# A change to a kernel

A Trainium2 kernel in raw Bass. Each change is traced through the code before it is run; then its result is given, and at the end why.

## The inputs

The reference program's inputs, by name, type and shape:

~~~text
x: float32 [2, 1024, 256]
ctx_1024: float32 [2, 77, 256]
mask_BxS2_bf1: bool [2, 77]
mask_Bx1x1xS2_ik0: int32 [2, 1, 1, 77]
L0_attn_Wq: float32 [256, 256]
L0_attn_Wk: float32 [256, 256]
L0_attn_Wv: float32 [256, 256]
L0_attn_Wo: float32 [256, 256]
L0_attn_W_down_kv: float32 [256, 64]
L0_attn_W_up_k: float32 [64, 256]
L0_attn_W_up_v: float32 [64, 256]
L0_xattn_Wq: float32 [256, 256]
L0_xattn_bq: float32 [256]
L0_xattn_Wk: float32 [256, 256]
L0_xattn_bk: float32 [256]
L0_xattn_Wv: float32 [256, 256]
L0_xattn_bv: float32 [256]
L0_xattn_Wo: float32 [256, 256]
L0_xattn_bo: float32 [256]
L0_ffn_w1: float32 [1024, 256]
L0_ffn_b1: float32 [1024]
L0_ffn_w2: float32 [256, 1024]
L0_ffn_b2: float32 [256]
L1_attn_Wq: float32 [256, 256]
L1_attn_bq: float32 [256]
L1_attn_Wk: float32 [256, 256]
L1_attn_bk: float32 [256]
L1_attn_Wv: float32 [256, 256]
L1_attn_bv: float32 [256]
L1_attn_Wo: float32 [256, 256]
L1_attn_bo: float32 [256]
L1_attn_random_matrix: float32 [16, 64]
L1_xattn_Wq: float32 [256, 256]
L1_xattn_bq: float32 [256]
L1_xattn_Wk: float32 [256, 256]
L1_xattn_bk: float32 [256]
L1_xattn_Wv: float32 [256, 256]
L1_xattn_bv: float32 [256]
L1_xattn_Wo: float32 [256, 256]
L1_xattn_bo: float32 [256]
L1_ffn_Wg: float32 [256, 8]
L1_ffn_bg: float32 [8]
L1_ffn_W1: float32 [8, 256, 1024]
L1_ffn_b1: float32 [8, 1024]
L1_ffn_W2: float32 [8, 1024, 256]
L1_ffn_b2: float32 [8, 256]
~~~

## The kernel

This version passes the check below. Parts that the changes do not touch are left out, as marked.

~~~python
from contextlib import ExitStack
import numpy as np
import concourse.bass as bass
from concourse import mybir
F32 = mybir.dt.float32
BF16 = mybir.dt.bfloat16
U32 = mybir.dt.uint32
I32 = mybir.dt.int32
ALU = mybir.AluOpType
ACT = mybir.ActivationFunctionType
AX = mybir.AxisListType.X
P = 128
B, S, D, H = 2, 1024, 256, 16
HD = D // H
T = B * S
KD = D // P
HP = P // HD
NT = T // P
TPG = 4
NG = NT // TPG
G = TPG * P
QT = S // P
C = 77
L = 64
F = 1024
FT = F // P
# ... lines 27 to 33 stand in the diff
DECAY = 0.01 * 0.01
ROUND = 1.5 * 2.0 ** 23
def wait(eng, sem, value):
    if isinstance(value, int) and value <= 0:
        return
    eng.wait_ge(sem, value)
class Steps:
    def __init__(self, eng, sem, start=0):
        self.eng, self.sem, self.n = eng, sem, start
# ... lines 43 to 45 left out
    def wait(self):
        self.eng.wait_ge(self.sem, self.n)
class Core:
    def __init__(self, nc):
        self.nc, self.block = nc, 0
        self.sems, self.zeroed = [], []
    def sb(self, ctx, name, shape, dt=F32):
        return ctx.enter_context(self.nc.sbuf_tensor(f"{name}_sb", list(shape), dt))
    def sem(self, name):
        self.sems.append(self.nc.alloc_semaphore(name=f"b{self.block}_{name}"))
        return self.sems[-1]
    def next_block(self):
        for s in self.zeroed:
            self.nc.release_semaphore(s)
        for s in self.sems:
            self.nc.gpsimd.sem_clear(s)
        self.sems, self.zeroed = [], self.sems
        self.block += 1
# ... lines 64 to 71 left out
    def wait(self, eng):
        eng.wait_ge(self.done, 16 * len(self.copies))
def clear_slots(k, pool, zeros_set):
    pool.memset(k.zeros[:, :], 0.0).then_inc(zeros_set, 1)
    pool.wait_ge(zeros_set, 1)
    pool.dma_start(k.slots_x.rearrange("(t p) n -> p t n", p=P),
                   k.zeros[:, :].unsqueeze(1).to_broadcast([P, SLOT_TILES, SLOT])).then_inc(k.slots_zeroed, 16)
# ... lines 79 to 81 left out
def load_tokens(k, d):
    nc = k.nc
    k.next_block()
    x_in, small_in = [k.sem(f"x_in{g}") for g in range(NG)], k.sem("small_in")
    with nc.Block() as block:
        @block.sync
        def _(sp):
            for g in range(NG):
                b, q = divmod(g * TPG, QT)
                sp.dma_start(k.x[:, g * TPG:(g + 1) * TPG, :],
                             d["x"][b, q * P:(q + TPG) * P, :].rearrange("(t p) n -> p t n", p=P)).then_inc(x_in[g], 16)
            sp.dma_start(k.ident[:, :], d["c_ident"]).then_inc(small_in, 16)
            sp.dma_start(k.hmask[:, :], d["c_hmask"]).then_inc(small_in, 16)
            sp.wait_ge(small_in, 2 * 16)
        @block.vector
        def _(dve):
            for t in range(NT):
                if t % TPG == 0:
                    dve.wait_ge(x_in[t // TPG], 16)
                dve.bn_stats(k.stats[:, t, :], k.x[:, t, :])
    k.stats_known = True
def normalise(k, loads, keep=None):
    nc = k.nc
    k.next_block()
    dve_own, var_ready, std_ready = k.sem("dve_own"), k.sem("var_ready"), k.sem("std_ready")
    xn_ready, turned, xt_done, loaded = k.sem("xn_ready"), k.sem("turned"), k.sem("xt_done"), k.sem("loaded")
    with ExitStack() as c, nc.Block() as block:
# ... lines 109 to 114 left out
        if keep is None:
            ring = k.sb(c, f"xn{sid}", [P, 2 * TPG, D])
        def xn(t):
            return ring[:, t % (2 * TPG), :] if keep is None else keep[:, t, 0:D]
        @block.sync
        def _(sp):
            for dst, src in loads:
                sp.dma_start(dst, src).then_inc(loaded, 16)
            wait(sp, loaded, 16 * len(loads))
        @block.vector
        def _(dve):
# ... lines 126 to 135 left out
            own.did(dve.reciprocal(rstd[:, :], std[:, :]))
# ... lines 137 to 143 left out
            own.did(dve.reciprocal(rstd[:, :], std2[:, :]))
            own.wait()
            for t in range(NT):
# ... lines 147 to 149 left out
                dve.tensor_scalar(xn(t), k.x[:, t, :], mv[:, t, 0:1], rstd[:, t:t + 1],
                                  ALU.subtract, ALU.mult).then_inc(xn_ready, 1)
        @block.scalar
        def _(act):
            act.wait_ge(var_ready, 1)
            act.activation(std[:, :], var[:, :], ACT.Sqrt).then_inc(std_ready, 1)
            for g in range(NG):
                act.wait_ge(turned, g + 1)
                for kd in range(KD):
                    act.activation(k.xt[:, kd, g * G:(g + 1) * G], k.ps[:, 2 * (g % 2) + kd, :],
                                   ACT.Copy).then_inc(xt_done, 1)
        @block.tensor
        def _(pe):
            for g in range(NG):
                wait(pe, xt_done, KD * (g - 1))
                for j in range(TPG):
                    pe.wait_ge(xn_ready, g * TPG + j + 1)
                    for kd in range(KD):
                        last = pe.transpose(k.ps[:, 2 * (g % 2) + kd, j * P:(j + 1) * P],
                                            xn(g * TPG + j)[:, kd * P:(kd + 1) * P], k.ident[:, :])
                last.then_inc(turned, 1)
def project_out(k, w, bias, attn):
    nc = k.nc
    k.next_block()
    bias_in, biased = k.sem("bias_in"), k.sem("biased")
    turned, at_done = k.sem("turned"), k.sem("at_done")
    out_ready, added = k.sem("out_ready"), k.sem("added")
    with ExitStack() as c, nc.Block() as block:
        sid = k.block
        at = k.sb(c, f"at{sid}", [P, KD, 2, G])
        bb = k.sb(c, f"bb{sid}", [P, D])
        @block.sync
        def _(sp):
            if bias is not None:
                sp.dma_start(bb[:, :], bias.partition_broadcast(P)).then_inc(bias_in, 16)
        @block.gpsimd
        def _(pool):
            if bias is not None:
                pool.wait_ge(bias_in, 16)
                for t in range(NT):
                    pool.tensor_tensor(k.x[:, t, :], k.x[:, t, :], bb[:, :], ALU.add).then_inc(biased, 1)
        @block.tensor
        def _(pe):
            def turn(g):
                wait(pe, at_done, KD * (g - 1))
                for j in range(TPG):
                    for kd in range(KD):
                        last = pe.transpose(k.ps[:, 2 * (g % 2) + kd, j * P:(j + 1) * P],
                                            attn[:, g * TPG + j, kd * P:(kd + 1) * P], k.ident[:, :])
                last.then_inc(turned, 1)
            turn(0)
            for g in range(NG):
                if g + 1 < NG:
                    turn(g + 1)
                for j in range(TPG):
                    t = g * TPG + j
                    if j == 0:
                        pe.wait_ge(at_done, KD * (g + 1))
                    wait(pe, added, t - TPG + 1)
                    for kd in range(KD):
                        last = pe.matmul(k.ps[:, 4 + j, 0:D], at[:, kd, g % 2, j * P:(j + 1) * P], w[:, kd, :],
                                         start=kd == 0, stop=kd == KD - 1)
                    last.then_inc(out_ready, 1)
        @block.scalar
        def _(act):
            for g in range(NG):
                act.wait_ge(turned, g + 1)
                wait(act, out_ready, (g - 1) * TPG)
                for kd in range(KD):
                    act.activation(at[:, kd, g % 2, :], k.ps[:, 2 * (g % 2) + kd, :], ACT.Copy).then_inc(at_done, 1)
        @block.vector
        def _(dve):
            for t in range(NT):
                if bias is not None:
                    dve.wait_ge(biased, t + 1)
                dve.wait_ge(out_ready, t + 1)
                dve.tensor_tensor(k.x[:, t, :], k.x[:, t, :], k.ps[:, 4 + t % TPG, 0:D], ALU.add).then_inc(added, 1)
                if t > 0:
                    dve.wait_ge(added, t)
                    dve.bn_stats(k.stats[:, t - 1, :], k.x[:, t - 1, :])
            dve.wait_ge(added, NT)
            dve.bn_stats(k.stats[:, NT - 1, :], k.x[:, NT - 1, :])
        k.stats_known = True
def latent_projections(k, v_heads, fade_in, stacks, later):
    nc = k.nc
    k.next_block()
# ... lines 236 to 241 left out
    SLOTS = 6
    stored = [k.sem(f"stored{s}") for s in range(SLOTS)]
    fade_arrived = k.sem("fade_arrived")
    scale = 1.0 / 16.0
    NP = NG * 2 * KD
# ... lines 247 to 249 left out
    with ExitStack() as c, nc.Block() as block:
        wsum = k.sb(c, "wsum", [P, KD, D])
        wkv = k.sb(c, "wkv", [P, KD, L])
        lat = k.sb(c, "lat", [L, T])
        parts = k.sb(c, "parts", [P, SLOTS, 3, G], BF16)
        fade = k.sb(c, "fade", [P, 2, S])
        rest = k.sb(c, "rest", [P, 4, G])
# ... lines 257 to 261 left out
        def _(pe):
# ... lines 263 to 281 left out
            for g in range(NG):
                rows = slice(g * G, (g + 1) * G)
# ... lines 284 to 353 left out
        def _(pool):
            for e in range(NV):
                pool.wait_ge(part2_done, e + 1)
                pool.wait_ge(rest1_done, e + 1)
                pool.tensor_tensor(parts[:, e % SLOTS, 2, :], rest[:, e % 4, :], parts[:, e % SLOTS, 1, :],
                                   ALU.subtract).then_inc(part3_done, 1)
        @block.scalar
        def _(act):
            def copy_latent(g):
                act.wait_ge(lat_ready, g + 1)
                act.activation(lat[:, g * G:(g + 1) * G], k.ps[0:L, 4, :], ACT.Copy).then_inc(lat_done, 1)
            def first_part(e):
                act.wait_ge(faded, e + 1)
                wait(act, stored[e % SLOTS], 16 * (e // SLOTS))
# ... lines 368 to 390 left out
        def _(sp):
# ... lines 392 to 394 left out
            for e in range(NV):
# ... lines 396 to 399 left out
                scratch = stacks.q_scratch if s < 2 else stacks.k_scratch
                sp.wait_ge(part3_done, e + 1)
                rows = slice(b * D + m * P, b * D + (m + 1) * P)
                sp.dma_start(scratch[version, :, half, rows, :].rearrange("c p n -> p c n") if s < 2 else
                             scratch[version, :, rows, half * G:(half + 1) * G].rearrange("c p n -> p c n"),
                             parts[:, e % SLOTS, :, :]).then_inc(stored[e % SLOTS], 16)
                if e == 19:
                    for x in range(SLOTS):
                        sp.wait_ge(stored[x], 16 * len(range(x, 16, SLOTS)))
                if 20 <= e < 26:
                    load_stacks(sp, stacks, 0, e - 20)
            for x in range(SLOTS):
                sp.wait_ge(stored[x], 16 * len(range(x, NV, SLOTS)))
# ... lines 413 to 415 left out
HEADS = 4
def load_stacks(eng, stacks, g, piece):
    n, half = divmod(g, 2)
    b, first = divmod(n * HEADS, H)
    rows = slice(b * D + first * HD, b * D + (first + HEADS) * HD)
# ... lines 421 to 431 left out
def latent_attention(k, v_heads, attn, decay, inner, stacks):
# ... lines 433 to 446 left out
    PARTS = 3
# ... lines 448 to 479 left out
    with ExitStack() as c, nc.Block() as block:
# ... lines 481 to 490 left out
        inv = k.sb(c, "inv", [P, 2, TPG, HEADS])
# ... lines 492 to 500 left out
        def _(sp):
            def store_peaks(g):
                sp.wait_ge(peaks_copied, g + 1)
                sp.dma_start(stacks.q[ROWS:ROWS + PARTS, g % 3, :, :, :].rearrange("p v h n -> p (v h n)"),
                             peak_rows[:, g % 2, :]).then_inc(peaks_in, 16)
            for g in range(1, 3):
                for piece in range(6):
                    load_stacks(sp, stacks, g, piece)
            store_peaks(0)
            for g in range(1, GROUPS):
                store_peaks(g)
                if g + 2 < GROUPS:
                    sp.wait_ge(key_scored, g * UNITS)
                    for piece in range(6):
                        load_stacks(sp, stacks, g + 2, piece)
# ... lines 516 to 610 left out
        def _(pool):
# ... lines 612 to 617 left out
            def stage_values(n):
                b, first = divmod(n * HEADS, H)
                wait(pool, summed, (n - 1) * 2 * QT)
                pool.tensor_copy(vh[:, n % 2, :, :, 0:HD], v_heads[:, b * H + first:b * H + first + HEADS, :, :]).then_inc(v_staged, 1)
# ... lines 622 to 657 left out
        def _(dve):
            def weight(g):
                b, first = divmod(g // 2 * HEADS, H)
# ... lines 661 to 663 left out
                dve.reciprocal(inv[:, g % 2, :, :], o[:, :, :, HD]).then_inc(inverted, 1)
# ... lines 665 to 697 left out
            def clipped_path():
# ... lines 699 to 723 left out
                def clip_unit(g, i, h):
# ... lines 725 to 727 left out
                    wide = peak_wide[:, :, :].rearrange("p (h j) n -> p h j n", j=TPG)
# ... lines 729 to 756 left out
        def _(act):
# ... lines 758 to 774 left out
            def copy_mix(g):
                act.wait_ge(summed, (g + 1) * QT)
# ... lines 777 to 804 left out
def cross_attention(k, attn, wq, wk, wv, operands, later):
# ... lines 806 to 817 left out
    SLOTS = KD * PAIR
    UNITS = NG * SLOTS
    VW = 32
    PARTS = 3
# ... lines 822 to 825 left out
    with ExitStack() as c, nc.Block() as block:
# ... lines 827 to 846 left out
        inv = k.sb(c, f"inv{sid}", [P, 2, H])
        mix = k.sb(c, f"mix{sid}", [P, 2, SLOTS, G])
        @block.sync
        def _(sp):
            later.start(sp)
# ... lines 852 to 859 left out
        def _(pe):
# ... lines 861 to 869 left out
            def project(n):
                g, m = divmod(n, KD)
                wait(pe, q_done, n if n >= KD * 2 else n - 1)
                if n >= KD * 2:
                    pe.wait_ge(peaks_copied, 1 if n < KD * NG - 1 else 2)
# ... lines 875 to 878 left out
            def scores(t, half):
# ... lines 880 to 885 left out
                for kd in range(KD):
                    for r in range(2 * half, 2 * half + 2):
                        rows = slice(32 * r, 32 * r + 32)
# ... lines 889 to 892 left out
            def turn_peaks(g):
                pe.wait_ge(peaks_split, TPG * (g + 1))
                if g < 2:
                    pe.wait_ge(q_done, [KD * 2, KD * NG - 1][g])
# ... lines 897 to 901 left out
            def key_scores(n):
# ... lines 903 to 908 left out
                for r in range(RG):
                    rows = slice(32 * r, 32 * r + 32)
# ... lines 911 to 914 left out
                for r in range(RG):
                    rows = slice(32 * r, 32 * r + PARTS * SLOTS)
# ... lines 917 to 931 left out
            def turn_mix(t):
                g, q = divmod(t, TPG)
                pe.wait_ge(mix_copied, SLOTS * (g + 1))
                if turn_bank(t) == 7:
                    pe.wait_ge(q_done, KD * NG)
                    wait(pe, weighted, t)
                    pe.wait_ge(peaks_copied, min(NG, (t + 5) // TPG + 1))
# ... lines 939 to 975 left out
        def _(pool):
            own = Steps(pool, split_own)
            pool.memset(peak_parts[:, :, :, :, :], 0.0).then_inc(parts_zeroed, 1)
            pool.wait_ge(parts_zeroed, 1)
            for t in range(NT):
                g, j = divmod(t, TPG)
                parts = [peak_parts[:, g % 2, j, :, x * SLOTS:(x + 1) * SLOTS] for x in range(PARTS)]
                pool.wait_ge(peaked, 2 * (t + 1))
                wait(pool, peaks_turned, g - 1)
                own.did(pool.tensor_copy(parts[0], peak[:, j, :, :]))
                own.wait()
                own.did(pool.tensor_tensor(peak_rest[:, :, :], peak[:, j, :, :], parts[0], ALU.subtract))
                own.wait()
                own.did(pool.tensor_copy(parts[1], peak_rest[:, :, :]))
                own.wait()
                pool.tensor_tensor(parts[2], peak_rest[:, :, :], parts[1], ALU.subtract).then_inc(peaks_split, 1)
                pool.wait_ge(peaks_split, t + 1)
        @block.vector
        def _(dve):
# ... lines 995 to 1032 left out
            def weight(t):
                dve.wait_ge(mix_turned, t + 1)
                o = k.ps[:, turn_bank(t), :].rearrange("p (h d) -> p h d", d=VW)
                dve.reciprocal(inv[:, t % 2, :], o[:, :, HD]).then_inc(inverted, 1)
                dve.wait_ge(inverted, t + 1)
                dve.tensor_tensor(attn[:, t, 0:D].rearrange("p (h d) -> p h d", d=HD), o[:, :, 0:HD],
                                  inv[:, t % 2, :].unsqueeze(2).to_broadcast([P, H, HD]), ALU.mult).then_inc(weighted, 1)
# ... lines 1040 to 1052 left out
        def _(act):
# ... lines 1054 to 1058 left out
            def copy_peaks(g):
                act.wait_ge(peaks_turned, g + 1)
                act.activation(peak_t[:, g * G:(g + 1) * G], k.ps[:, 7, :], ACT.Copy).then_inc(peaks_copied, 1)
# ... lines 1062 to 1101 left out
        def _(sp):
            raws.start(sp)
        @block.tensor
        def _(pe):
            pe.wait_ge(summed, 3)
            pe.matmul(k.ps[:, 0, 0:2], ones[:, :], part[:, :], start=True, stop=True).then_inc(totalled, 1)
        @block.scalar
        def _(act):
            raws.wait(act)
            for i in range(2):
                act.activation(tmp[i][:, :], raws.tiles[i][:, :], ACT.Abs, accum_out=part[:, i:i + 1]).then_inc(summed, 1)
        @block.vector
        def _(dve):
            own = Steps(dve, own_sem)
            dve.memset(ones[:, :], 1.0).then_inc(summed, 1)
            raws.wait(dve)
            dve.wait_ge(totalled, 1)
            own.did(dve.tensor_scalar(mean[:, :], k.ps[:, 0, 0:2], 1.0 / (F * D), 1e-5, ALU.mult, ALU.max))
            own.wait()
            own.did(dve.reciprocal(wsc[:, :], mean[:, :]))
            own.wait()
            own.did(dve.reciprocal(winvs[:, :], wsc[:, :]))
            for i in range(2):
                own.did(dve.tensor_scalar(tmp[i][:, :], raws.tiles[i][:, :], wsc[:, i:i + 1], ROUND, ALU.mult, ALU.add))
                own.wait()
                own.did(dve.tensor_scalar(raws.tiles[i][:, :], tmp[i][:, :], -ROUND, -1.0, ALU.add, ALU.max))
                own.wait()
                own.did(dve.tensor_scalar(quants[i], raws.tiles[i][:, :], 1.0, None, ALU.min))
            own.wait()
def ternary_ffn(k, w1q, w2q, winv, b1, b2):
# ... lines 1132 to 1139 left out
    hq_ready, h_turned, hqt_done, down_ready, added = (
        k.sem("hq_ready"), k.sem("h_turned"), k.sem("hqt_done"), k.sem("down_ready"), k.sem("added"))
    NF = F // 512
    normalised, x_squared = k.sem("normalised"), k.sem("x_squared")
    with ExitStack() as c, nc.Block() as block:
# ... lines 1145 to 1162 left out
        def _(sp):
            sp.dma_start(b1b[:, :], b1.partition_broadcast(P)).then_inc(loaded, 16)
            sp.dma_start(b2b[:, :], b2.partition_broadcast(P)).then_inc(loaded, 16)
# ... lines 1166 to 1191 left out
        def _(dve):
# ... lines 1193 to 1254 left out
            for t in range(NT):
# ... lines 1256 to 1258 left out
                dve.scalar_tensor_tensor(out=k.x[:, t, :], in0=k.ps[:, 6 + t % 2, 0:D], scalar=xinv[:, t:t + 1],
                                         in1=k.x[:, t, :], op0=ALU.mult, op1=ALU.add).then_inc(added, 1)
# ... lines 1261 to 1292 left out
        def _(pe):
# ... lines 1294 to 1319 left out
            for t in range(NT):
                pe.wait_ge(hqt_done, t + 1)
                wait(pe, added, t - 1)
# ... lines 1323 to 1334 left out
def feature_attention(k, attn, wq, wk, wv, operands):
# ... lines 1336 to 1353 left out
    with ExitStack() as c, nc.Block() as block:
# ... lines 1355 to 1368 left out
        inv = k.sb(c, "l_inv", [P, 2, H])
# ... lines 1370 to 1372 left out
        def _(pe):
# ... lines 1374 to 1386 left out
            def key_features(t):
# ... lines 1388 to 1391 left out
                for kd in range(KD):
                    for a in range(2):
                        rows = slice(64 * a, 64 * a + 64)
                        last = pe.matmul(k.ps[:, 2 * (t % 2) + a, kd * 4 * M:(kd + 1) * 4 * M],
                                         pj[rows, g % 2, kd, j * P:(j + 1) * P],
                                         rbd4[rows, :, :].rearrange("p h m -> p (h m)"), start=True, stop=True)
                last.then_inc(x_ready, 1)
            def key_value(t):
                b, q = divmod(t, QT)
# ... lines 1401 to 1404 left out
                for kd in range(KD):
                    for j in range(PAIR):
                        s = kd * PAIR + j
                        for r in range(RG):
                            last = pe.matmul(k.ps[VW * r:VW * (r + 1), 7, s * M:(s + 1) * M],
                                             va[:, t, kd * HP + PAIR * r + j, :], kp[:, t % 3, r // 2, kd, 2 * (r % 2) + j, :],
                                             start=q == 0 and s == 0, stop=q == QT - 1, skip_group_check=True)
# ... lines 1412 to 1415 left out
            for t in range(NT):
# ... lines 1417 to 1419 left out
                if 1 <= j <= KD:
                    n = KD * (g + 1) + j - 1
                    project(n, wk if g + 1 < NG else wq)
                if t > 1:
                    key_value(t - 2)
            def query_features(n):
                g, u = divmod(n - KU, TPG)
                kd, half = divmod(u, 2)
                if u == 0:
                    pe.wait_ge(proj_done, KD * (NG + g + 1))
                wait(pe, feat_done, n - 1)
                for r in range(2 * half, 2 * half + 2):
                    rows = slice(32 * r, 32 * r + 32)
                    last = pe.matmul(k.ps[:, 2 * (n % 2) + r % 2, :], rbd2[rows, :, :].rearrange("p h m -> p (h m)"),
                                     pj[rows, g % 2, kd, :], start=True, stop=True)
                last.then_inc(x_ready, 1)
            def mix_values(n):
                g, u = divmod(n - KU, TPG)
                b, (kd, half) = g * TPG // QT, divmod(u, 2)
# ... lines 1439 to 1454 left out
            for n in range(KU, KU + QU + LATE):
                i = n - KU
                if i < QU:
                    query_features(n)
                    g, u = divmod(i, TPG)
                    if u < KD and g + 1 < NG:
                        project(KD * (NG + g + 1) + u, wq)
                if i < 2:
                    key_value(NT - 2 + i)
                if i == 1:
                    pe.wait_ge(kv_copied, B)
                    for b in range(B):
# ... lines 1467 to 1474 left out
        def _(act):
            def copy_proj(n):
# ... lines 1477 to 1479 left out
                bias = bk_sb if g < NG else bq_sb
# ... lines 1481 to 1495 left out
            for n in range(KU + QU + 2):
                if n < KU + QU:
# ... lines 1498 to 1501 left out
                    elif n >= KU and j < KD and g + 1 < 2 * NG:
# ... lines 1503 to 1506 left out
        def _(dve):
# ... lines 1508 to 1537 left out
            def copy_kv(b):
                dve.wait_ge(kv_used, QT * (b + 1))
                dve.tensor_copy(kvt[:, b, :, :].rearrange("p k n -> p (k n)"), k.ps[:, 7, 0:2 * P]).then_inc(kv_copied, 1)
            def spread_kv():
                dve.wait_ge(kv_turned, 1)
                src = k.ps[:, 6, :].rearrange("p (b k r n) -> p b k r n", b=B, k=KD, n=VW)
# ... lines 1544 to 1549 left out
            def weight(t):
# ... lines 1551 to 1554 left out
                dve.reciprocal(inv[:, t % 2, :], den[:, t % 2, :]).then_inc(inverted, 1)
                dve.wait_ge(inverted, t + 1)
                dve.tensor_tensor(attn[:, t, 0:D].rearrange("p (h d) -> p h d", d=HD), o[:, :, 0:HD],
                                  inv[:, t % 2, :].unsqueeze(2).to_broadcast([P, H, HD]), ALU.mult).then_inc(weighted, 1)
            own.wait()
            copy_v(0)
            for n in range(KU + QU + 1):
# ... lines 1562 to 1565 left out
                if n == QT + 1:
# ... lines 1567 to 1570 left out
                if n - KU >= LATE:
                    weight(n - KU - LATE)
            for t in range(QU - LATE + 1, NT):
                weight(t)
def route(k, r, xn, scratch, wg, bg, b1, w2, b2):
    nc = k.nc
    k.next_block()
# ... lines 1578 to 1583 left out
    numbered = k.sem("numbered")
    with ExitStack() as c, nc.Block() as block:
# ... lines 1586 to 1589 left out
        before = k.sb(c, "before", [P, P])
# ... lines 1591 to 1595 left out
        ssum = k.sb(c, "gate_sum", [P, NT])
        inv = k.sb(c, "gate_inv", [P, NT])
        best = k.sb(c, "best", [P, NT, 8])
        best_at = k.sb(c, "best_at", [P, NT, 8], U32)
        at = k.sb(c, "at_f", [P, NT, 8])
        hot = k.sb(c, "hot", [P, 2, NT, E])
# ... lines 1602 to 1608 left out
        first = k.sb(c, "first_tile", [P, E])
        place = k.sb(c, "place", [P, NT, E])
        place_r = k.sb(c, "place_r", [P, 2, NT])
        owned = k.sb(c, "owned", [P, SLOT_TILES, E])
        owner = k.sb(c, "owner", [1, SLOT_TILES])
        cwt = k.sb(c, "cwt", [E, NT, P])
        def wide(a):
            return a.unsqueeze(2).to_broadcast([P, NT, E])
        @block.sync
        def _(sp):
            sp.dma_start(wg_sb[:, :, :], wg.rearrange("(k p) n -> p k n", p=P)).then_inc(loaded, 16)
            sp.dma_start(bg_sb[:, :], bg.partition_broadcast(P)).then_inc(loaded, 16)
            sp.dma_start(b2_sb[:, :], b2).then_inc(loaded, 16)
            sp.dma_start(iota[:, :], k.iota_in).then_inc(loaded, 16)
            sp.dma_start(before[:, :], k.before_in).then_inc(loaded, 16)
            sp.dma_start(numbers[:, :], k.numbers_in).then_inc(loaded, 16)
            sp.dma_start(r.b1[:, :, :], b1.rearrange("e p k -> p e k")).then_inc(weights_in, 16)
            r.w1_in.start(sp)
            for e in range(E):
                sp.dma_start(r.w2[:, e, :, :], w2[e].rearrange("(k p) n -> p k n", p=P)).then_inc(weights_in, 16)
            sp.wait_ge(weights_in, (E + 1) * 16)
            r.w1_in.wait(sp)
        @block.gpsimd
        def _(pool):
# ... lines 1633 to 1639 stand in the diff
                                        in_=xn[:, t, :], in_offset=None).then_inc(scattered, 16)
            pool.wait_ge(scattered, 2 * NT * 16)
        @block.tensor
        def _(pe):
            pe.wait_ge(loaded, 96)
            for t in range(NT):
                for kd in range(KD):
                    last = pe.matmul(k.ps[:, 0, t * E:(t + 1) * E], k.xt[:, kd, t * P:(t + 1) * P], wg_sb[:, kd, :],
# ... lines 1648 to 1655 left out
            for g in range(NG):
# ... lines 1657 to 1664 left out
        def _(act):
            act.wait_ge(exp_ready, 1)
            act.activation(prob[:, :, :].rearrange("p t e -> p (t e)"), logit[:, :, :].rearrange("p t e -> p (t e)"),
                           ACT.Exp).then_inc(exp_done, 1)
            for g in range(NG):
                act.wait_ge(turned, g + 1)
                act.activation(cwt[:, g * TPG:(g + 1) * TPG, :].rearrange("p t n -> p (t n)"), k.ps[0:E, 1 + g, :],
                               ACT.Copy).then_inc(turned_done, 1)
        @block.vector
        def _(dve):
            own = Steps(dve, own_sem)
            def step(ins):
                own.did(ins)
                own.wait()
            dve.wait_ge(loaded, 96)
            dve.tensor_copy(xn[:, :, D], numbers[:, :]).then_inc(numbered, 1)
            dve.wait_ge(gated, 1)
            step(dve.tensor_tensor(logit[:, :, :], k.ps[:, 0, 0:NT * E].rearrange("p (t e) -> p t e", e=E),
                                   bg_sb[:, :].unsqueeze(1).to_broadcast([P, NT, E]), ALU.add))
            step(dve.tensor_reduce(m1[:, :], logit[:, :, :], AX, ALU.max))
            dve.tensor_tensor(logit[:, :, :], logit[:, :, :], wide(m1[:, :]), ALU.subtract).then_inc(exp_ready, 1)
            dve.wait_ge(exp_done, 1)
            step(dve.tensor_reduce(ssum[:, :], prob[:, :, :], AX, ALU.add))
            step(dve.reciprocal(inv[:, :], ssum[:, :]))
            step(dve.tensor_tensor(prob[:, :, :], prob[:, :, :], wide(inv[:, :]), ALU.mult))
            for t in range(NT):
                own.did(dve.max(best[:, t, :], prob[:, t, :]))
            own.wait()
            for t in range(NT):
# ... lines 1694 to 1706 stand in the diff
                step(dve.tensor_tensor(upto[:, t + 1, :], upto[:, t, :], total[:, t, :], ALU.add))
            step(dve.tensor_scalar(tiles[:, :], upto[:, NT, :], 1.0 / P, None, ALU.mult))
            step(dve.tensor_tensor(over[:, :, :], tiles[:, :].unsqueeze(2).to_broadcast([P, E, NT]),
                                   iota[:, 0:NT].unsqueeze(1).to_broadcast([P, E, NT]), ALU.is_gt))
            own.did(dve.memset(first[:, 0:1], 0.0))
            step(dve.tensor_reduce(tiles[:, :], over[:, :, :], AX, ALU.add))
            for e in range(1, E):
                step(dve.tensor_tensor(first[:, e:e + 1], first[:, e - 1:e], tiles[:, e - 1:e], ALU.add))
            step(dve.tensor_tensor(place[:, :, :], upto[:, 0:NT, :],
                                   k.ps[:, 7, 0:NT * E].rearrange("p (t e) -> p t e", e=E), ALU.add))
            step(dve.tensor_scalar(tiles[:, :], first[:, :], float(P), None, ALU.mult))
            step(dve.tensor_tensor(place[:, :, :], place[:, :, :], tiles[:, :].unsqueeze(1).to_broadcast([P, NT, E]), ALU.add))
            for n in range(2):
                step(dve.tensor_tensor(weighed[:, :, :], hot[:, n, :, :], place[:, :, :], ALU.mult))
                step(dve.tensor_reduce(place_r[:, n, :], weighed[:, :, :], AX, ALU.add))
            dve.tensor_copy(r.slot[:, :, :], place_r[:, :, :]).then_inc(placed, 1)
            step(dve.tensor_tensor(owned[:, :, :], iota[:, 0:SLOT_TILES].unsqueeze(2).to_broadcast([P, SLOT_TILES, E]),
                                   first[:, :].unsqueeze(1).to_broadcast([P, SLOT_TILES, E]), ALU.is_ge))
# ... lines 1725 to 1743 stand in the diff
    pre_ready, h_done = k.sem("pre_ready"), k.sem("h_done")
    y_ready, y_copied, to_taken = k.sem("y_ready"), k.sem("y_copied"), k.sem("to_taken")
    BODY = 2
    NB = (SLOT_TILES - 1) // BODY
    HALF = FT // 2
    idle_in, row_step = k.sem("idle_in"), k.sem("row_step")
    with ExitStack() as c, nc.Block() as block:
# ... lines 1751 to 1759 stand in the diff
        def bodies(eng, step):
            for s in range(BODY):
                step(0, s)
            with eng.Fori(1, NB - 1) as i:
                for s in range(BODY):
                    step(i, s)
            for s in range(BODY):
                step(NB - 1, s)
            step(NB, 0)
        def exists(i, s):
            return not isinstance(i, int) or i * BODY + s < SLOT_TILES
        @block.sync
        def _(sp):
            def step(i, s):
                n = i * BODY + s
# ... lines 1775 to 1781 stand in the diff
            def turn_x(i, s):
                n = i * BODY + s
                u = s % 2
                pe.wait_ge(x_in[u], (i + s // BODY + 1) * 16)
                wait(pe, x_copied, n)
                for kd in range(KD):
                    last = pe.transpose(k.ps[:, 7, (u * KD + kd) * P:(u * KD + kd + 1) * P],
                                        xs[:, u, kd * P:(kd + 1) * P], k.ident[:, :])
                last.then_inc(x_turned, 1)
            def up(i, s):
                n = i * BODY + s
# ... lines 1793 to 1803 left out
            def down(i, s):
                n = i * BODY + s
                pe.wait_ge(h_done, 2 * n + 2)
                wait(pe, y_copied, n)
                pe.nop(nofuse=True)
                e = pe.value_load(r.owner[0:1, bass.ds(n, 1)], min_val=0, max_val=E - 1)
                for f in range(FT):
                    last = pe.matmul(k.ps[:, 6, s * D:(s + 1) * D], ht[:, s, f, :],
                                     r.w2[:, bass.ds(e, 1), f, :].rearrange("p a n -> p (a n)"), start=f == 0, stop=f == FT - 1)
                last.then_inc(y_ready, 1)
            def step(i, s):
                if exists(i, s + 1):
                    up(i, s + 1)
                if exists(i, s + 2):
                    turn_x(i, s + 2)
                down(i, s)
# ... lines 1820 to 1822 left out
            bodies(pe, step)
        @block.gpsimd
        def _(pool):
            def step(i, s):
# ... lines 1827 to 1835 stand in the diff
            def copy_x(i, s):
                n = i * BODY + s
                u = s % 2
                act.wait_ge(x_turned, n + 1)
                wait(act, pre_ready, 2 * (n - 1))
                act.activation(xst[:, u, :, :].rearrange("p k n -> p (k n)"), k.ps[:, 7, u * D:(u + 1) * D],
                               ACT.Copy).then_inc(x_copied, 1)
            def hidden(i, s):
                n = i * BODY + s
                act.wait_ge(chosen, 2 * n + 2)
                wait(act, y_ready, n - 1)
                for f in range(FT):
                    if f % HALF == 0:
                        act.wait_ge(pre_ready, 2 * n + f // HALF + 1)
                    ins = act.activation(ht[:, s, f, :], k.ps[:, 2 * s + f // HALF, (f % HALF) * P:(f % HALF + 1) * P],
                                         ACT.Gelu_apprx_tanh, bias=b1[:, s, f:f + 1])
                    if f % HALF == HALF - 1:
                        ins.then_inc(h_done, 1)
            def step(i, s):
                hidden(i, s)
                if exists(i, s + 2):
                    copy_x(i, s + 2)
            copy_x(0, 0)
            copy_x(0, 1)
            bodies(act, step)
        @block.vector
        def _(dve):
            def take_rows(i, s):
                u, later = s % 2, s // BODY
                dve.wait_ge(x_in[u], (i + later + 1) * 16)
# ... lines 1866 to 1877 stand in the diff
                wait(dve, pre_ready, 2 * (n - 1))
                wait(dve, h_done, 2 * (n - 1))
                dve.nop(nofuse=True)
                e = dve.value_load(r.owner[0:1, bass.ds(n, 1)], min_val=0, max_val=E - 1)
                dve.tensor_copy(w1[:, u, :, :].rearrange("p k n -> p (k n)"),
                                r.w1[:, bass.ds(e, 1), :, :].rearrange("p a k n -> p (a k n)")).then_inc(chosen, 1)
                dve.tensor_copy(b1[:, u, :], r.b1[:, bass.ds(e, 1), :].rearrange("p a n -> p (a n)")).then_inc(chosen, 1)
            def step(i, s):
                n = i * BODY + s
                if exists(i, s + 1):
                    take_rows(i, s + 1)
                if exists(i, s + 2):
                    choose(i, s + 2)
# ... lines 1891 to 1897 stand in the diff
            take_rows(0, 0)
# ... lines 1899 to 1939 stand in the diff
       "L1_attn_random_matrix", "L1_xattn_bq", "L1_xattn_bk", "L1_xattn_bv", "L1_xattn_bo",
       "L1_ffn_Wg", "L1_ffn_bg", "L1_ffn_W1", "L1_ffn_b1", "L1_ffn_W2", "L1_ffn_b2"]
TURNED = {"wk_t": "L0_attn_Wk", "wv_t": "L0_attn_Wv", "x0q": "L0_xattn_Wq", "x0k": "L0_xattn_Wk", "x0v": "L0_xattn_Wv",
          "x0o": "L0_xattn_Wo", "x1q": "L1_xattn_Wq", "x1k": "L1_xattn_Wk", "x1v": "L1_xattn_Wv", "x1o": "L1_xattn_Wo",
# ... lines 1944 to 1948 left out
def program(nc, d, out):
    with ExitStack() as ctx:
        k = Core(nc)
        k.x = k.sb(ctx, "x", [P, NT, D])
        k.xt = k.sb(ctx, "xt", [P, KD, T])
        attn = k.sb(ctx, "attn", [P, NT, SLOT])
        k.ident = k.sb(ctx, "ident", [P, P])
        k.hmask = k.sb(ctx, "hmask", [P, HP])
        k.iota_in, k.before_in, k.numbers_in, k.idle_in = d["c_iota"], d["c_before"], d["c_numbers"], d["c_idle"]
        k.ps = ctx.enter_context(nc.psum_tensor("banks", [P, 8, 512], F32))
        k.stats, k.stats_known = k.sb(ctx, "stats", [P, NT, 6]), False
        k.zeros = k.sb(ctx, "zeros", [P, SLOT])
        k.slots_zeroed = nc.alloc_semaphore(name="slots_zeroed")
        k.slots_x = nc.dram_tensor("slots_x", (SLOT_TILES * P, SLOT), F32).ap()
        load_tokens(k, d)
        with ExitStack() as c:
            stacks = Stacks()
            stacks.q_scratch = nc.dram_tensor("q_parts", (2, 3, 2, B * D, G), BF16).ap()
            stacks.k_scratch = nc.dram_tensor("k_parts", (2, 3, B * D, S), BF16).ap()
            stacks.q = k.sb(c, "q_stack", [P, 3, 2, HEADS, G], BF16)
            stacks.k = k.sb(c, "k_stack", [P, 2, 2, HEADS, S], BF16)
            stacks.arrived = [nc.alloc_semaphore(name=f"stacks{slot}") for slot in range(3)]
# ... lines 1971 to 1975 left out
            decay = k.sb(c, "decay", [P, (2 * QT - 1) * P])
            inner = k.sb(c, "inner", [P, (2 * QT - 1) * P])
# ... lines 1978 to 1982 left out
            v_heads = k.sb(c, "v_heads", [P, B * H, QT, HD])
# ... lines 1984 to 2010 left out
        with ExitStack() as c:
# ... lines 2012 to 2015 left out
            with ExitStack() as c2:
                w, loads = square_weights(k, c2, d, ["x1q", "x1k", "x1v", "x1o"])
                operands, more = context_operands(k, c2, d, 1, d["c_mask1"], d["c_fill1"], -1e9)
                normalise(k, loads + more)
                cross_attention(k, attn, w["x1q"], w["x1k"], w["x1v"], operands, r.w1_in)
# ... lines 2021 to 2037 stand in the diff
    for _ in range(3):
        m, e = np.frexp(v)
        part = np.trunc(m * 256.0) / 256.0 * 2.0 ** e
        rows.append(part)
        v = v - part
    assert v == 0
    out = np.zeros((4, 32, P), np.float32)
    out[:, 0:3, :] = np.array(rows, np.float32)[None, :, None]
    return out.reshape(P, P)
def layout(inputs):
    a = {n: np.ascontiguousarray(inputs[n]) for n in INS}
    for n, src in TURNED.items():
        a[n] = np.ascontiguousarray(np.swapaxes(np.asarray(inputs[src]), -1, -2))
    for n in COLUMNS:
        b = np.asarray(inputs[n])
        a[n] = np.ascontiguousarray(np.swapaxes(b.reshape(b.shape[:-1] + (-1, P)), -1, -2))
    a["c_ctx_t"] = np.ascontiguousarray(np.asarray(inputs["ctx_1024"]).reshape(B * C, D).T)
    a["c_mask0"] = np.ascontiguousarray(inputs["mask_BxS2_bf1"]).view(np.uint8).reshape(B * C)
    a["c_mask1"] = np.ascontiguousarray(inputs["mask_Bx1x1xS2_ik0"]).reshape(B * C)
    for n in ("0", "1"):
        a["c_keymask" + n] = np.ascontiguousarray(a["c_mask" + n].reshape(B, C).T)
    a["c_fill0"], a["c_fill1"] = split3(-1e8), split3(-1e9)
# ... lines 2060 to 2067 stand in the diff
    for name in ("L0_attn_Wq", "L0_attn_W_up_k"):
        a[name] = np.ascontiguousarray(a[name][:, by_channel])
    a["c_minus_ones"] = np.full((3, 2 * 2 * HEADS * S // 2), 0xBF80BF80, np.uint32).view(np.float32)
    ahead = np.arange(width)[None, :] - (QT - 1) * P - np.arange(P)[:, None]
    own_tile = (np.arange(width)[None, :] >= (QT - 1) * P) & (np.arange(width)[None, :] < QT * P)
    a["c_inner"] = np.where(own_tile & (ahead > 0), np.exp(-2.0 * DECAY * ahead), 1.0).astype(np.float32)
    a["c_fade"] = np.exp(DECAY * np.array([-1.0, 1.0])[:, None] * np.arange(S)[None, :]).astype(np.float32)
    a["c_decay"] = np.exp(-DECAY * np.abs(np.arange(P)[:, None] + (QT - 1) * P - np.arange(width)[None, :])).astype(np.float32)
    return a
def kernel(**inputs):
    import concourse.bacc as bacc
    from concourse.bass_utils import run_bass_kernel_spmd
    nc = bacc.Bacc("TRN2", target_bir_lowering=False, num_devices=1)
# ... lines 2081 to 2087 stand in the diff
~~~

## The check

Each version is built for the chip and then run in the instruction-level simulator with its race detector on. The run must end, and the outputs must be finite and agree with the reference within bounds. A version can fail by a data race, a semaphore race, a deadlock, NaN or inf, wrong values, a read of memory that it has not written, or a refusal by the build. The simulator fills memory that was never written with NaN and refuses most reads of bytes that still belong to an earlier tile.

## Change 1, to the kernel above

~~~diff
--- before.py
+++ after.py
@@ -27,7 +27,8 @@
 M = 64
 E = 8
 SLOT_TILES = 2 * NT + E - 1
-SLOT = D + 2
+SLOT = D + 5
+LATER = 2 * T
 IOTA = 40
 LN_EPS = 1e-5
 CLAMP = 10000.0
@@ -1633,7 +1634,7 @@
             pool.memset(ones[:, :], 1.0).then_inc(ones_set, 1)
             pool.wait_ge(k.slots_zeroed, 16)
             pool.wait_ge(placed, 1)
-            pool.wait_ge(numbered, 2)
+            pool.wait_ge(numbered, 4)
             for n in range(2 * NT):
                 choice, t = divmod(n, NT)
                 pool.indirect_dma_start(out=scratch.x[:, :], out_offset=bass.IndirectOffsetOnAxis(ap=r.slot[:, choice, t:t + 1], axis=0),
@@ -1694,13 +1695,18 @@
                 own.did(dve.max_index(best_at[:, t, :], best[:, t, :], prob[:, t, :]))
             own.wait()
             step(dve.tensor_copy(at[:, :, :], best_at[:, :, :]))
-            dve.tensor_scalar(xn[:, :, D + 1], at[:, :, 0], 1.0, None, ALU.add).then_inc(numbered, 1)
+            dve.tensor_scalar(xn[:, :, D + 1:D + 3], at[:, :, 0:2], 1.0, None, ALU.add).then_inc(numbered, 1)
             for n in range(2):
                 own.did(dve.tensor_tensor(hot[:, n, :, :], iota[:, 0:E].unsqueeze(1).to_broadcast([P, NT, E]),
                                           wide(at[:, :, n]), ALU.is_equal))
             own.wait()
             dve.tensor_tensor(both[:, :, :], hot[:, 0, :, :], hot[:, 1, :, :], ALU.add).then_inc(hot_done, 1)
             own.did(dve.memset(upto[:, 0, :], 0.0))
+            step(dve.tensor_tensor(ssum[:, :], best[:, :, 0], best[:, :, 1], ALU.add))
+            step(dve.tensor_scalar(ssum[:, :], ssum[:, :], 1e-8, None, ALU.add))
+            step(dve.reciprocal(inv[:, :], ssum[:, :]))
+            for n in range(2):
+                dve.tensor_tensor(xn[:, :, D + 3 + n], best[:, :, n], inv[:, :], ALU.mult).then_inc(numbered, 1)
             dve.wait_ge(counted, 1)
             step(dve.tensor_copy(total[:, :, :], k.ps[:, 7, NT * E:2 * NT * E].rearrange("p (t e) -> p t e", e=E)))
             for t in range(NT):
@@ -1725,19 +1731,17 @@
             step(dve.tensor_reduce(r.owned[:, :], owned[:, :, :], AX, ALU.add))
             step(dve.tensor_scalar(owner[:, :], r.owned[0:1, :], -1.0, None, ALU.add))
             own.did(dve.tensor_copy(r.owner[:, :], owner[:, :]))
-            step(dve.tensor_tensor(ssum[:, :], best[:, :, 0], best[:, :, 1], ALU.add))
-            step(dve.tensor_scalar(ssum[:, :], ssum[:, :], 1e-8, None, ALU.add))
-            step(dve.reciprocal(inv[:, :], ssum[:, :]))
+            dve.wait_ge(numbered, 4)
             for n in range(2):
-                step(dve.tensor_tensor(r.weight[:, n, :], best[:, :, n], inv[:, :], ALU.mult))
-                step(dve.tensor_tensor(hot[:, n, :, :], hot[:, n, :, :], wide(r.weight[:, n, :]), ALU.mult))
+                step(dve.tensor_tensor(hot[:, n, :, :], hot[:, n, :, :], wide(xn[:, :, D + 3 + n]), ALU.mult))
             dve.tensor_tensor(cw[:, :, :], hot[:, 0, :, :], hot[:, 1, :, :], ALU.add).then_inc(cw_done, 1)
             for t in range(NT):
                 dve.wait_ge(b2_ready, t + 1)
                 dve.tensor_tensor(k.x[:, t, :], k.x[:, t, :], k.ps[:, 5 + t % 2, 0:D], ALU.add).then_inc(b2_added, 1)
-def experts(k, r, scratch):
+def experts(k, r, scratch, out):
     nc = k.nc
     k.next_block()
+    out_in = k.sem("out_in")
     x_in = [k.sem(f"x_in{u}") for u in range(2)]
     y_out = [k.sem(f"y_out{u}") for u in range(2)]
     x_turned, x_copied, chosen = k.sem("x_turned"), k.sem("x_copied"), k.sem("chosen")
@@ -1751,9 +1755,10 @@
         w1 = k.sb(c, "tile_w1", [P, 2, KD, F])
         b1 = k.sb(c, "tile_b1", [P, 2, FT])
         xs = k.sb(c, "slots_x", [P, 2, SLOT])
-        is_best = k.sb(c, "is_best", [P, 2])
+        shares = k.sb(c, "shares", [P, 2, 2])
+        share = k.sb(c, "share", [P, 2])
         to = k.sb(c, "output_row", [P, 2], U32)
-        idle = k.sb(c, "idle_rows", [P, SLOT_TILES])
+        spare = k.sb(c, "spare_rows", [P, 1])
         xst = k.sb(c, "slots_xt", [P, 2, KD, P])
         ys = k.sb(c, "slots_y", [P, 2, D])
         ht = k.xt[:, 0, :].rearrange("p (u f n) -> p u f n", u=2, f=FT)
@@ -1775,7 +1780,9 @@
                 wait(sp, x_turned, n - 1)
                 wait(sp, to_taken, n - 1)
                 sp.dma_start(xs[:, s, :], scratch.x[bass.ds(n * P, P), :]).then_inc(x_in[s], 16)
-            sp.dma_start(idle[:, :], k.idle_in).then_inc(idle_in, 16)
+            sp.dma_start(spare[:, :], k.idle_in).then_inc(idle_in, 16)
+            sp.dma_start(out[0:T, :].rearrange("(t p) n -> p t n", p=P), k.x[:, :, :]).then_inc(out_in, 16)
+            sp.dma_start(out[T:T + P, :], k.zeros[:, 0:D]).then_inc(out_in, 16)
             bodies(sp, step)
         @block.tensor
         def _(pe):
@@ -1827,9 +1834,14 @@
                 n = i * BODY + s
                 pool.wait_ge(to_taken, n + 1)
                 pool.wait_ge(y_copied, n + 1)
+                if s > 0:
+                    pool.wait_ge(y_out[s - 1], (i + 1) * 16)
+                elif not (isinstance(i, int) and i == 0):
+                    pool.wait_ge(y_out[BODY - 1], i * 16)
                 pool.nop(nofuse=True)
-                pool.indirect_dma_start(out=scratch.y[:, :], out_offset=bass.IndirectOffsetOnAxis(ap=to[:, s:s + 1], axis=0),
-                                        in_=ys[:, s, :], in_offset=None).then_inc(y_out[s], 16)
+                pool.indirect_dma_start(out=out[:, :], out_offset=bass.IndirectOffsetOnAxis(ap=to[:, s:s + 1], axis=0),
+                                        in_=ys[:, s, :], in_offset=None, compute_op=ALU.add).then_inc(y_out[s], 16)
+            pool.wait_ge(out_in, 2 * 16)
             bodies(pool, step)
         @block.scalar
         def _(act):
@@ -1866,12 +1878,14 @@
                 if not (isinstance(i, int) and i + later == 0):
                     dve.wait_ge(y_out[u], (i + later) * 16)
                 tile = bass.ds(i * BODY + s, 1)
-                dve.tensor_tensor(is_best[:, u:u + 1], xs[:, u, D + 1:SLOT], r.owned[:, tile], ALU.is_equal).then_inc(row_step, 1)
-                dve.wait_ge(row_step, 2 * (i * BODY + s) + 1)
-                dve.scalar_tensor_tensor(out=is_best[:, u:u + 1], in0=is_best[:, u:u + 1], scalar=float(T), in1=xs[:, u, D:D + 1],
-                                         op0=ALU.mult, op1=ALU.add).then_inc(row_step, 1)
-                dve.wait_ge(row_step, 2 * (i * BODY + s) + 2)
-                dve.tensor_tensor(to[:, u:u + 1], is_best[:, u:u + 1], idle[:, tile], ALU.max).then_inc(to_taken, 1)
+                dve.tensor_tensor(shares[:, u, :], xs[:, u, D + 1:D + 3], r.owned[:, tile].to_broadcast([P, 2]),
+                                  ALU.is_equal).then_inc(row_step, 1)
+                dve.wait_ge(row_step, 3 * (i * BODY + s) + 1)
+                dve.tensor_tensor(shares[:, u, :], shares[:, u, :], xs[:, u, D + 3:SLOT], ALU.mult).then_inc(row_step, 1)
+                dve.scalar_tensor_tensor(out=to[:, u:u + 1], in0=xs[:, u, D:D + 1], scalar=float(LATER), in1=spare[:, :],
+                                         op0=ALU.add, op1=ALU.min).then_inc(to_taken, 1)
+                dve.wait_ge(row_step, 3 * (i * BODY + s) + 2)
+                dve.tensor_tensor(share[:, u:u + 1], shares[:, u, 0:1], shares[:, u, 1:2], ALU.add).then_inc(row_step, 1)
             def choose(i, s):
                 n = i * BODY + s
                 u = s % 2
@@ -1891,7 +1905,8 @@
                 dve.wait_ge(y_ready, n + 1)
                 if not (isinstance(i, int) and i == 0):
                     dve.wait_ge(y_out[s], i * 16)
-                dve.tensor_copy(ys[:, s, :], k.ps[:, 6, s * D:(s + 1) * D]).then_inc(y_copied, 1)
+                dve.wait_ge(row_step, 3 * n + 3)
+                dve.tensor_scalar(ys[:, s, :], k.ps[:, 6, s * D:(s + 1) * D], share[:, s:s + 1], None, ALU.mult).then_inc(y_copied, 1)
             choose(0, 0)
             choose(0, 1)
             dve.wait_ge(idle_in, 16)
@@ -1899,41 +1914,6 @@
             bodies(dve, step)
             for s in range(BODY):
                 dve.wait_ge(y_out[s], (NB + (s == 0)) * 16)
-def combine(k, r, scratch, out):
-    nc = k.nc
-    k.next_block()
-    y_in = [k.sem(f"y_in{u}") for u in range(TPG)]
-    added, stored = k.sem("added"), k.sem("stored")
-    with nc.Block() as block:
-        rows = k.xt[:, :, :].rearrange("p k n -> p (k n)").rearrange("p (u t n) -> p u t n", u=TPG, n=D)
-        @block.sync
-        def _(sp):
-            def fetch(n):
-                g, choice = divmod(n, 2)
-                wait(sp, added, (n - TPG + 1) * TPG)
-                first = SLOT_TILES * P + (1 - choice) * T + g * G
-                sp.dma_start(rows[:, n % TPG, :, :], scratch.y[first:first + G, :].rearrange("(t p) n -> p t n", p=P)
-                             ).then_inc(y_in[n % TPG], 16)
-            for n in range(2 * NG):
-                fetch(n)
-        @block.vector
-        def _(dve):
-            for n in range(2 * NG):
-                g, choice = divmod(n, 2)
-                dve.wait_ge(y_in[n % TPG], 16 * (n // TPG + 1))
-                wait(dve, added, n * TPG)
-                for j in range(TPG):
-                    t = g * TPG + j
-                    dve.scalar_tensor_tensor(out=k.x[:, t, :], in0=rows[:, n % TPG, j, :], scalar=r.weight[:, choice, t:t + 1],
-                                             in1=k.x[:, t, :], op0=ALU.mult, op1=ALU.add).then_inc(added, 1)
-        @block.scalar
-        def _(act):
-            for g in range(NG):
-                act.wait_ge(added, 2 * TPG * (g + 1))
-                b, q = divmod(g * TPG, QT)
-                act.dma_start(out[b, q * P:(q + TPG) * P, :].rearrange("(t p) n -> p t n", p=P),
-                              k.x[:, g * TPG:(g + 1) * TPG, :]).then_inc(stored, 16)
-            act.wait_ge(stored, NG * 16)
 INS = ["x", "L0_attn_W_down_kv", "L0_attn_W_up_k", "L0_attn_W_up_v", "L0_attn_Wq", "L0_attn_Wo",
        "L0_xattn_bq", "L0_xattn_bk", "L0_xattn_bv", "L0_xattn_bo", "L0_ffn_b1", "L0_ffn_b2",
        "L1_attn_Wq", "L1_attn_bq", "L1_attn_Wk", "L1_attn_bk", "L1_attn_Wv", "L1_attn_bv", "L1_attn_Wo", "L1_attn_bo",
@@ -2021,17 +2001,14 @@
                 project_out(k, w["x1o"], d["L1_xattn_bo"], attn)
             r.w2 = k.sb(c, "experts_w2", [P, E, FT, D])
             r.slot = k.sb(c, "slot", [P, 2, NT], U32)
-            r.weight = k.sb(c, "choice_weight", [P, 2, NT])
             r.owned = k.sb(c, "tile_owned", [P, SLOT_TILES])
             r.owner = k.sb(c, "tile_owner", [1, SLOT_TILES], I32)
             scratch = Slots()
             scratch.x = k.slots_x
-            scratch.y = nc.dram_tensor("outputs_y", (2 * T + SLOT_TILES * P, D), F32).ap()
             r.b1 = k.sb(c, "experts_b1", [P, E, FT])
             normalise(k, [], keep=attn)
             route(k, r, attn, scratch, d["L1_ffn_Wg"], d["L1_ffn_bg"], d["L1_ffn_b1"], d["L1_ffn_W2"], d["L1_ffn_b2"])
-            experts(k, r, scratch)
-            combine(k, r, scratch, out)
+            experts(k, r, scratch, out)
 COLUMNS = ["L0_xattn_bq", "L0_xattn_bk", "L1_attn_bq", "L1_attn_bk", "L1_xattn_bq", "L1_xattn_bk", "L1_ffn_b1"]
 def split3(v):
     rows = []
@@ -2060,8 +2037,8 @@
     a["c_ident"] = np.eye(P, dtype=np.float32)
     a["c_hmask"] = (np.arange(P)[:, None] // HD == np.arange(HP)[None, :]).astype(np.float32)
     a["c_iota"] = np.repeat(np.arange(IOTA, dtype=np.float32)[None, :], P, axis=0)
-    a["c_idle"] = np.ascontiguousarray(np.arange(SLOT_TILES * P, dtype=np.float32).reshape(SLOT_TILES, P).T)
-    a["c_numbers"] = np.ascontiguousarray((SLOT_TILES * P + np.arange(T, dtype=np.float32)).reshape(NT, P).T)
+    a["c_idle"] = T + np.arange(P, dtype=np.float32)[:, None]
+    a["c_numbers"] = np.ascontiguousarray((np.arange(T, dtype=np.float32) - LATER).reshape(NT, P).T)
     a["c_before"] = np.triu(np.ones((P, P), np.float32), 1)
     width = (2 * QT - 1) * P
     by_channel = np.arange(D).reshape(H // HEADS, HEADS, HD).transpose(0, 2, 1).reshape(D)
@@ -2081,7 +2058,7 @@
     arrays = layout(inputs)
     d = {n: nc.dram_tensor(f"in_{n}", a.shape, mybir.dt.from_np(a.dtype), kind="ExternalInput").ap()
          for n, a in arrays.items()}
-    out = nc.dram_tensor("out_0", (B, S, D), F32, kind="ExternalOutput").ap()
+    out = nc.dram_tensor("out_0", (T + P, D), F32, kind="ExternalOutput").ap()
     program(nc, d, out)
     got = run_bass_kernel_spmd(nc, [{f"in_{n}": a for n, a in arrays.items()}], core_ids=[0])
-    return got.results[0]["out_0"]
+    return np.asarray(got.results[0]["out_0"])[0:T].reshape(B, S, D)
~~~

### Trace

1. The hunks, in order.
   - Constants: `SLOT` 258 to 261, `LATER = 4096`. This widens `attn`, `k.zeros`, `slots_x` and `xs`.
   - Route, pool: waits `numbered` for 4.
   - Route, vector: `xn` columns 257:259 get both expert numbers, and 259 and 260 get the normalised weights, computed earlier. The tail uses `xn` in place of `r.weight`.
   - Experts: new `out_in`, `shares`, `share`, `spare`. Sync preloads `out`. Pool scatters with add into `out`, serialised on `y_out`. Vector computes row and share, and scales `ys`.
   - `combine`, `scratch.y` and `r.weight` go. `c_idle`, `c_numbers` and the `out` shape change.

2. Is every column of `xn` written before the scatter? `xn[:, :, D]` gives `numbered` 1, `D + 1:D + 3` gives 2, and the two `D + 3 + n` writes give 3 and 4. All four are Vector increments, and 4 needs all of them. With `SLOT` = 261 the columns are 256, 257–258, 259 and 260, so none is left unwritten. The shapes `at[:, :, 0:2]` and `xn[:, :, 257:259]` are both [128, 16, 2].

3. The moved arithmetic. `best` is complete after the `own.wait()` that precedes `max_index`. `ssum` and `inv` were last read by the `reciprocal` and the `prob` step after it, each of which waited. The sum, the 1e-8 add and the reciprocal are each in `step`, so each `[P, NT]` result is complete before it is read. The Trainium skill, on VectorE, warns that the pipeline flush alone does not make a same-engine read-after-write safe; here `step` supplies the wait. The weights are read later in `wide(xn[:, :, D + 3 + n])`, after `dve.wait_ge(numbered, 4)`. The pool's scatter reads the same bytes at that time, and two reads do not conflict. `hot` is scaled in place only after `both` and `weighed` have read it, with steps between.

4. Does the router tail lose a wait? The old `step` after `own.did(dve.tensor_copy(r.owner...))` also covered that copy. The new `step` on `hot` waits for the whole `own` count, so the copy stays covered.

5. Row numbers. A real slot holds token − 4096; `+ LATER` gives 0..2047, and `min` with `spare` = 2048 + p keeps the token. An empty slot holds 0 from the zero fill, giving 4096, and `min` gives 2048 + p. These are exact in fp32, and all are below T + P = 2176. Can one scatter name a row twice? A tile belongs to one expert, and a token's two choices are different experts, so a token occurs at most once per tile. Spare rows differ by partition. Duplicates, which would lose an addend, do not arise.

6. Shares. `xs` 257:259 hold expert + 1 for both choices, and `r.owned` is owner + 1, as `owner = owned - 1` shows. Equality gives a 1 in at most one column; multiplied by columns 259:261 and summed, it is that choice's weight. An empty slot holds 0 against at least 1, so its share is 0 and a finite product times 0 adds 0. The spare rows are preset from `k.zeros[:, 0:D]`, so they are not unwritten.

7. `row_step` counts. Tile n makes three increments: equality, mult, final add. Tile 0 waits 1 and 2, and the copy waits 3. Tile 1 waits 4 and 5, and its copy waits 6. Tile 17 waits 52 and 53, then 54. `SLOT_TILES` = 39 and `NB` = 19, so the last is n = 38: 115, 116, then 117, and 39·3 = 117 are made. `step` n takes tile n + 1 before its copy, so the increments for 3n + 3 already stand earlier in the queue. No wait is unreachable.

8. `to_taken` now comes from the `scalar_tensor_tensor` right after the mult, with no wait between. Could sync reload `xs[:, s]` while the mult still reads? The load for n waits `to_taken` n − 1, that is tile n − 2. The skill's VectorE page says the next op does not start until the pipe empties, and its PSUM page says that ScalarE/VectorE queues are strict FIFO. The mult precedes the op that increments, so its reads are over. The final add reads only `shares`.

9. Reuse of `share`, `shares` and `to`. Tile n + 2 rewrites them after `y_out[u]` reaches the count for tile n: `take_rows(0, 2)` has `later` = 1 and waits 16. That scatter followed `y_copied`, which followed the reading of `share`. The index read by the DMA is finished too.

10. Accumulating DMAs. Two tiles can add to one token row, and the DMA page warns that overlapping accumulates lose data unless the earlier semaphore is awaited. Pool at (0,0) waits nothing on `y_out`; (0,1) waits `y_out[0]` ≥ 16; (1,0) waits `y_out[1]` ≥ 16; (9,1) waits `y_out[0]` ≥ 160; (19,0) waits `y_out[1]` ≥ 304 = 19·16. Each equals exactly what was issued before, so only one scatter is in flight. No foreign increment can fill a count.

11. The preload of `out`. Two sync DMAs share `out_in`, and pool waits for the full 32 before `bodies`, so partial increments cannot pass it. `k.x` was finished in the route block and no printed line of experts writes it; `ht` lies in `k.xt`. The layout `(t p) n` matches `k.x[p, t]`. Sync has no wait on pool before its loads, so no cycle forms.

12. Operands. The add scatter is issued from GpSimd, where accumulate belongs, from SBUF to DRAM in fp32. `tensor_scalar` reads one PSUM tensor with a [P, 1] SBUF scalar, which is legal. The bank 6 hand-over still runs through `y_copied`. `r.owned[:, tile].to_broadcast([P, 2])` starts from [P, 1]. That the builder takes `compute_op` on the indirect form is not shown by printed lines.

13. Removed waits. `combine` held `stored` for the output. Now `out_in` is awaited by pool, and the last scatters by vector: `y_out[0]` 20·16 and `y_out[1]` 19·16, matching 20 and 19 scatters. `c_idle` [128, 1] fits `spare`, and `idle_in` still gets one DMA. The host slices 0:T and reshapes.

14. Space. `attn` grows by 192 B, `zeros` by 12 and `xs` by 24, while `idle` shrinks by 152 and `r.weight` by 128. In the earlier blocks the growth is 204 B; their totals cannot be formed from the printed lines.

15. Weighing. No fault was found. The riskiest new access is the read-modify-write of `out` by successive tiles, closed by `pool.wait_ge(y_out[s - 1], (i + 1) * 16)` with its counterpart for s = 0, and by `pool.wait_ge(out_in, 2 * 16)`. What remains is builder acceptance and hidden space. The forecast is a pass.

Verdict before the run: it passes the check (chance of passing: 84 in 100).

### Result

The version passed the check. It also gave the right result on a Trainium2 chip.

## Why change 1 passed

A near version failed with a data race:

~~~text
RaceCondition: Single-core race (core 0)
WRITE(slots_x_sb) without proper synchronization with prior op READ(slots_x_sb) which is DVE instruction #1606, but this WRITE is only synchronized with DVE instructions through #1605. The current op is SDMA packets on HWDGE queue of SP (qSPDynamicHW) engines 0,1,2,3,4,5,6,7,8,9,10,11,12,13,14,15 (#282 on engine 0).
Prior Instruction I-25247 : DVE TensorTensor out=[dt.float32@shares_sb_set:[[4, 128], [1, 2]]] in=[dt.float32@slots_x_sb_set+257:[[522, 128], [1, 2]], dt.float32@tile_owned_sb_set:[[39, 128], [0, 2]]] op=AluOpType.is_equal  update:S[b19_row_step]++1
[cut]
~~~

From that version to this one:

~~~diff
--- before.py
+++ after.py
@@ -1879,10 +1879,10 @@
                     dve.wait_ge(y_out[u], (i + later) * 16)
                 tile = bass.ds(i * BODY + s, 1)
-                dve.scalar_tensor_tensor(out=to[:, u:u + 1], in0=xs[:, u, D:D + 1], scalar=float(LATER), in1=spare[:, :],
-                                         op0=ALU.add, op1=ALU.min).then_inc(to_taken, 1)
                 dve.tensor_tensor(shares[:, u, :], xs[:, u, D + 1:D + 3], r.owned[:, tile].to_broadcast([P, 2]),
                                   ALU.is_equal).then_inc(row_step, 1)
                 dve.wait_ge(row_step, 3 * (i * BODY + s) + 1)
                 dve.tensor_tensor(shares[:, u, :], shares[:, u, :], xs[:, u, D + 3:SLOT], ALU.mult).then_inc(row_step, 1)
+                dve.scalar_tensor_tensor(out=to[:, u:u + 1], in0=xs[:, u, D:D + 1], scalar=float(LATER), in1=spare[:, :],
+                                         op0=ALU.add, op1=ALU.min).then_inc(to_taken, 1)
                 dve.wait_ge(row_step, 3 * (i * BODY + s) + 2)
                 dve.tensor_tensor(share[:, u:u + 1], shares[:, u, 0:1], shares[:, u, 1:2], ALU.add).then_inc(row_step, 1)
~~~

The tightest place is the reload of the two `xs` buffers. The sync engine refills `xs[:, s, :]` for tile n after `wait(sp, to_taken, n - 1)`, a count that tile n − 2, the last user of that buffer, supplies. Nothing printed makes it wait on `row_step`, so the `to_taken` increment must come after every Vector read of `xs`.

In this version the equality reads columns 257:259, the mult reads 259:261, and the `scalar_tensor_tensor` reads column 256 and increments `to_taken` last. The add that follows reads only `shares`. The equality is complete by the `row_step` wait before the mult, and the mult stands before the incrementing op in Vector's strict FIFO queue, so the `to_taken` increment covers both reads.

The near version put the `scalar_tensor_tensor` first. Its message shows an SP-queue write of `slots_x_sb` covered only through DVE #1605, while #1606, the `is_equal` that reads `slots_x_sb_set+257`, is not covered. #1605 is likely the moved op. The mult's read was equally uncovered there, though the printed message does not name it.

The deciding rule comes from the message: a semaphore covers Vector instructions up to the compute instruction that increments it, not later ones. The code supplies the order.

The trace in hindsight. Step 8 decided it: it asked whether sync could reload `xs[:, s]` while the mult still reads, and closed that with the order before the `to_taken` increment. That is the kind of fault the near version had, though its message names the equality's read, not the mult's. Step 15 ranked the accumulating scatter as riskier. Its waits recount correctly: 16, 16, 160 and 304. No count or verdict in the steps is false, but step 8 gives the VectorE page's pipe-empties rule without its exception: the page adds that a next op that is not held starts earlier. The queue order that step 8 also names is what carries its conclusion. The `row_step` counts (115, 116, 117) and the closing waits of 20·16 and 19·16 also hold. The result settles two doubts: the builder accepts `compute_op` on the indirect DMA (step 12), and the space fits (step 14, whose totals rested on left-out lines).

To carry over. When a change adds reads of a buffer that a DMA refills, check that the increment releasing the buffer sits, on the engine of those reads, on the last instruction reading it or on a later compute instruction, or comes behind a wait or an explicit drain that covers those reads. Reads placed after that increment on the same engine are not covered.
